# A change to a kernel

A Trainium2 kernel in raw Bass. Each change is traced through the code before it is run; then its result is given, and at the end why.

## The inputs

From the reference program:

~~~python
kernel_name = 'mk_prb_d1_jaxref_r8_7a434a'
_drawn_inputs = setup_inputs
def setup_inputs(seed: int=0):
    np.random.seed(seed)
    _w = jnp.asarray
    def _L0_attn_setup():
        import jax, jax.numpy as jnp
        import numpy as np
        B, N, D = (8, 128, 512)
        H = 8
        HEAD_DIM = D // H
        E = HEAD_DIM // H
        key = jax.random.key(seed)
        ks = jax.random.split(key, 7)
        s = 0.02
        return {'x': jax.random.normal(ks[0], (B, N, D), dtype=jnp.float32), 'Wqk_w': jax.random.normal(ks[1], (2 * HEAD_DIM, D), dtype=jnp.float32) * s, 'Wqk_b': jnp.zeros((2 * HEAD_DIM,), dtype=jnp.float32), 'Wv_w': jax.random.normal(ks[2], (HEAD_DIM, D), dtype=jnp.float32) * s, 'Wv_b': jnp.zeros((HEAD_DIM,), dtype=jnp.float32), 'Wo_w': jax.random.normal(ks[3], (D, HEAD_DIM), dtype=jnp.float32) * s, 'Wo_b': jnp.zeros((D,), dtype=jnp.float32)}
    _L0_attn_in = _L0_attn_setup()
    def _L0_ffn_setup():
        import jax, jax.numpy as jnp
        import numpy as np
        TOP_K = 2
        key = jax.random.key(seed)
        k0, k1, k2 = jax.random.split(key, 3)
        B, S, D, H, E = (4, 256, 512, 512, 8)
        sc = 1.0 / np.sqrt(D).astype(np.float32)
        x = jax.random.normal(k0, (B, S, D), dtype=jnp.float32)
        W_gate = jax.random.normal(k1, (D, E), dtype=jnp.float32) * sc
        b_gate = jnp.zeros((E,), dtype=jnp.float32)
        W_e = jax.random.normal(k2, (E, D, H), dtype=jnp.float32) * sc
        b_e = jnp.zeros((E, H), dtype=jnp.float32)
        return {'x': x, 'W_gate': W_gate, 'b_gate': b_gate, 'W_e': W_e, 'b_e': b_e}
    _L0_ffn_in = _L0_ffn_setup()
    _d = {'L0_attn_x': _L0_attn_in['x'], 'L0_attn_Wqk_w': _L0_attn_in['Wqk_w'], 'L0_attn_Wqk_b': _L0_attn_in['Wqk_b'], 'L0_attn_Wv_w': _L0_attn_in['Wv_w'], 'L0_attn_Wv_b': _L0_attn_in['Wv_b'], 'L0_attn_Wo_w': _L0_attn_in['Wo_w'], 'L0_attn_Wo_b': _L0_attn_in['Wo_b'], 'L0_ffn_W_gate': _L0_ffn_in['W_gate'], 'L0_ffn_b_gate': _L0_ffn_in['b_gate'], 'L0_ffn_W_e': _L0_ffn_in['W_e'], 'L0_ffn_b_e': _L0_ffn_in['b_e']}
    _x0 = _d['L0_attn_x']
    _d['L0_attn_x'] = jax.random.normal(jax.random.fold_in(jax.random.key(seed), 1), (4, 512, 512), dtype=_x0.dtype)
    del _x0
    return _d
def setup_inputs(seed=0):
    import zlib
    import numpy as np
    out = dict(_drawn_inputs(seed))
    spreads = {'L0_attn_Wqk_b': (0.0, 0.8),
     'L0_attn_Wv_b': (0.0, 0.8),
     'L0_attn_Wo_b': (0.0, 0.1),
     'L0_ffn_b_gate': (0.0, 0.1),
     'L0_ffn_b_e': (0.0, 0.1)}
    factors = {'L0_attn_Wqk_w': 8.0, 'L0_attn_Wv_w': 8.0, 'L0_attn_Wo_w': 8.0}
    for name, (base, spread) in spreads.items():
        noise = np.random.default_rng([zlib.crc32(name.encode()), seed]).standard_normal(out[name].shape)
        drawn = base * np.exp(spread * noise) if base else spread * noise
        out[name] = jnp.asarray(drawn.astype(out[name].dtype))
    for name, factor in factors.items():
        out[name] = (out[name] * factor).astype(out[name].dtype)
    return out
~~~

## The kernel

This version passes the check below. Parts that the changes do not touch are left out, as marked.

~~~python
from contextlib import ExitStack
import concourse.bass as bass
from concourse import mybir
F32 = mybir.dt.float32
F32R = mybir.dt.float32r
BF16 = mybir.dt.bfloat16
I32 = mybir.dt.int32
U32 = mybir.dt.uint32
ALU = mybir.AluOpType
ACT = mybir.ActivationFunctionType
AX = mybir.AxisListType
P = 128
B, N, D = 4, 512, 512
T = B * N
NT = T // P
KC = D // P
H, HE = 8, 8
HD = H * HE
G = 2
HG = H // G
NE, F = 8, 512
QT = N // P
NS = (2 * T + NE * (P - 1)) // P
NSE = NS + NS % 2
NC = 2 * NT
EPS = 1e-5
BY_128 = 1.5 * 2.0 ** 30
VC = HE + 1
V0 = 2 * HD
GC = V0 + H * VC
PW = GC + NE
RI = 6
RW = 5
RING = 3
GROUPS = ((0, 2), (2, 4), (4, 6), (6, 8), (8, 12), (12, 16))
# ... lines 36 to 45 left out
K_LAY, Q_LAY = (0, 1, 1, 1), (0, 2, 0, 2)
FREE_0, FREE_1 = NT, 2 * NT
SCORES_AT = 6, 22
assert SCORES_AT[0] + H * QT // 2 <= SCORES_AT[1] and SCORES_AT[1] + H * QT // 2 <= NS
FIRST_HALF, HALVES = 2, 48
UNREAD = 0
def attention_and_experts(nc, x, wqk, bqk, wv, bv, wo, bo, wg, bg, we, be, out):
    x_rows = x.rearrange("b n d -> (b n) d")
    out_rows = out.rearrange("b n d -> (b n) d")
    xn_dram = nc.dram_tensor("xn_rows", (T, D), F32).ap()
    y_dram = nc.dram_tensor("expert_rows", (NS * P, F), F32).ap()
    ctx = ExitStack()
    with ctx:
        def sb(name, shape, dt, where=ctx):
            return where.enter_context(nc.sbuf_tensor(name, shape, dt))
        def sem(name):
            return ctx.enter_context(nc.semaphore(name))
        ident = sb("ident", [P, P], F32)
        before = sb("before", [P, P], BF16)
# ... lines 65 to 69 left out
        bias_o = sb("bias_o", [P, D], F32)
        wo_hi = sb("wo_hi", [P, D], F32R)
        wo_lo = sb("wo_lo", [P, D], F32R)
        proj = sb("proj", [P, NT, PW], F32)
        slots_i = sb("slots_i", [P, 2, NT], I32)
# ... lines 75 to 85 stand in the diff
        rows_era.close()
        rout = ExitStack()
        hot_tile = sb("hot_tile", [P, NC, NSE], F32, rout)
        slot_p = sb("slot_p", [P, 2, NT, NE], F32, rout)
# ... lines 90 to 94 left out
        te_cmp = sb("te_cmp", [P, NS, NE], F32, rout)
        te_f = sb("te_f", [P, NS], F32, rout)
        slot_q = sb("slot_q", [P, 2, NC], F32, rout)
        rout.close()
        sb("row_in_place", [P, RI, D], F32)
        turned_era = ExitStack()
        t_hi = sb("t_hi", [P, 2, D], F32R, turned_era)
        t_lo = sb("t_lo", [P, 2, D], F32R, turned_era)
        turned_era.close()
        hot_row = sb("hot_row", [P, 3, 4, P], F32R)
        hot_val = sb("hot_val", [P, 3, 4, NSE], F32R)
        sb("hot_gap", [P, 4 * D - 12 * P - 12 * NSE], F32)
        sub = ExitStack()
# ... lines 108 to 113 left out
        bias_v = sb("bias_v", [P, HD], F32, sub)
        sub.close()
        lay_0 = sb("lay_0", [P, QT, G * P], F32)
        k_t0 = sb("k_t0", [P, G, N], F32R)
        q_t0 = sb("q_t0", [P, G, N], F32R)
        era = ExitStack()
        bias_e = sb("bias_e", [P, NE, F], F32, era)
# ... lines 121 to 131 stand in the diff
        q_t1 = sb("q_t1", [P, G, N], F32R)
        k_t2 = sb("k_t2", [P, G, N], F32R)
        q_t2 = sb("q_t2", [P, G, N], F32R)
        k_t3 = sb("k_t3", [P, G, N], F32R)
        q_t3 = sb("q_t3", [P, G, N], F32R)
# ... lines 137 to 142 stand in the diff
        ps_l = ctx.enter_context(nc.psum_tensor("ps_l", [P, 4, 512], F32))
        ps_r = ctx.enter_context(nc.psum_tensor("ps_r", [P, RING, 512], F32))
        ps_o = ctx.enter_context(nc.psum_tensor("ps_o", [P, 512], F32))
        ps_y, ps_t = ps_l[:, 0:2, :], ps_l[:, 2:4, :]
# ... lines 147 to 186 left out
        y_made = sem("y_made")
# ... lines 188 to 190 left out
        k_laid = [sem(f"k_laid{b}") for b in range(B)]
        q_laid = [sem(f"q_laid{b}") for b in range(B)]
        misc_filled = sem("misc_filled")
        freed_by_act = sem("freed_by_act")
        freed_by_dve = sem("freed_by_dve")
        scores_ready = sem("scores_ready")
        max_laid = sem("max_laid")
# ... lines 198 to 203 stand in the diff
        ya_in = [sem(f"ya_in{i}") for i in range(NT)]
        yb_in = [sem(f"yb_in{i}") for i in range(NT)]
        y_relu = sem("y_relu")
# ... lines 207 to 218 stand in the diff
                    35: [("q", 2, 0), ("q", 2, 1)]}.get(n, [])
        def batch_scores(b, first, count):
            return [("score", b, HG * (a // (HG * QT)) + a % HG, a // HG % QT) for a in range(first, first + count)]
        def tile_scores(n):
            for b in range(2):
                k = n - SCORES_AT[b]
                if 0 <= k < H * QT // 2 and k % 2 == 0:
                    return batch_scores(b, 2 * k, HG)
            return []
        def tile_maxima(n):
            for b in range(2):
                k = n - SCORES_AT[b]
                if 0 <= k < H * QT // 2:
                    return batch_scores(b, 2 * k, 2)
            return []
        def spread_scores():
            halves = [[] for t in range(2 * 2 * HG * B)]
            left = [("score", b, g * HG + j, i) for b in range(2, B) for g in range(G) for i in range(QT) for j in range(HG)]
            for k in range(HALVES):
                t = FIRST_HALF + k
                for n in range(2 * H * QT * k // HALVES, 2 * H * QT * (k + 1) // HALVES):
                    taken = [item[2] % HG for item in halves[t]] + [2 * (t % 2), 2 * (t % 2) + 1]
                    item = [item for item in left if item[2] % HG not in taken][0]
                    left.remove(item)
                    halves[t].append(item)
            return halves
        half_scores = spread_scores()
        TAIL = ("o", 0), ("o", 1), ("turn", 0), ("out", 0), ("out", 1), ("turn", 1), ("out", 2), ("out", 3)
        ring = [("k", 0, 0), ("k", 0, 1), ("q", 0, 0), ("q", 0, 1)]
        for n in range(NS):
            ring += tile_scores(n) + tile_jobs(n)
        for b in range(B):
# ... lines 251 to 253 left out
        in_tiles = 4 + sum(len(tile_scores(n) + tile_jobs(n)) for n in range(NS))
        in_bank = {item: n % (RING + 1) if n < in_tiles else (n - in_tiles) % RING for n, item in enumerate(ring)}
        user_before = {item: [other for other in ring[:n] if in_bank[other] == in_bank[item]][-1:] for n, item in enumerate(ring)}
        KEPT = ("k", "q", "max", "turn")
# ... lines 258 to 261 left out
        group_scores = {(b, g): [item for item in ring if item[0] == "score" and item[1] == b and item[2] // HG == g] for b in range(B) for g in range(G)}
        def ring_bank(item):
            return ps_r[:, in_bank[item], :] if in_bank[item] < RING else ps_o[:]
        def wait_kept(eng, item):
            if item[0] in KEPT:
                eng.wait_ge(freed_by_act, act_no[item] + 1)
            else:
                eng.wait_ge(freed_by_dve, dve_no[item] + 1)
# ... lines 270 to 272 left out
        def wait_filled(eng, job):
            eng.wait_ge(misc_filled, misc_no[job] + 1)
        def wait_tail(eng, kind, part):
            eng.wait_ge(misc_filled, len(misc_no) + TAIL.index((kind, part)) + 1)
        def logit_pair(half):
            return (ps_t, ps_y)[half]
        def tail_bank(i):
            return (ps_l[:, 2, :], ps_l[:, 3, :], ps_r[:, 2, :], ps_o[:])[i]
# ... lines 281 to 299 left out
        def lay_out(eng, step, steps, b, which):
            s, first, hi_at, lo_at, laid = ((0, 0.0, (2, 10), 18, q_laid[b]) if which == "q" else
                                            (1, 1.0, (2, 18), 10, k_laid[b]))
            exact = proj[:, QT * b:QT * (b + 1), 0:2 * HD].rearrange("p i (h e s) -> p i h e s", e=HE, s=2)[:, :, :, :, s]
            heads = lay[(Q_LAY if which == "q" else K_LAY)[b]][:].rearrange("p i (h c) -> p i h c", c=32)
            for at in hi_at:
                eng.tensor_copy(heads[:, :, :, at:at + HE].bitcast(F32R), exact).then_inc(step, 1)
            eng.memset(heads[:, :, :, 0:2], first).then_inc(step, 1)
            steps[0] += 3
            eng.wait_ge(step, steps[0])
            eng.tensor_tensor(heads[:, :, :, lo_at:lo_at + HE], exact, heads[:, :, :, hi_at[0]:hi_at[0] + HE],
                              ALU.subtract).then_inc(laid, 1)
        block = ctx.enter_context(nc.Block())
        @block.sync
        def _(sp):
# ... lines 315 to 347 left out
            sp.dma_start(bias_e[:], be.rearrange("(a e) h -> a e h", a=1).to_broadcast([P, NE, F])).then_inc(bias_e_in, 16)
# ... lines 349 to 353 left out
            def store(i):
                if i < NT - QT:
                    wait_kept(sp, ("out", i // QT, i % QT))
                else:
                    sp.wait_ge(res_made, i - (NT - QT) + 1)
                sp.dma_start(out_rows[i * P:(i + 1) * P, :], res[:, i % 4, :]).then_inc(res_out[i % 4], 16)
            sp.wait_ge(y_made, NS)
# ... lines 361 to 367 left out
        def _(pool):
            steps = [0]
            def link(ins):
                steps[0] += 1
                ins.then_inc(pool_step, 1)
                pool.wait_ge(pool_step, steps[0])
# ... lines 374 to 387 left out
            def root(g):
                ts = slice(*GROUPS[g])
                pool.wait_ge(var_ready, g + 1)
                link(pool.tensor_scalar(small[:, 0, ts], mv[:, ts, 1], EPS, None, ALU.add))
                pool.tensor_tensor(small[:, 2, ts], small[:, 0, ts], small[:, 4, ts], ALU.pow).then_inc(root_ready, 1)
            def pool_scales(g):
                ts = slice(*GROUPS[g])
                mean, d, r, a, s = mv[:, ts, 0], small[:, 0, ts], small[:, 2, ts], small[:, 1, ts], small[:, 3, ts]
                pool.wait_ge(var_ready, g + 1)
                link(pool.tensor_scalar(d, mv[:, ts, 1], EPS, None, ALU.add))
                link(pool.tensor_tensor(r, d, small[:, 4, ts], ALU.pow))
                link(pool.tensor_tensor(a, r, d, ALU.mult))
                link(pool.tensor_tensor(d, a, r, ALU.mult))
                link(pool.tensor_scalar(a, d, 0.5, -1.5, ALU.mult, ALU.add))
                link(pool.tensor_tensor(s, a, r, ALU.mult))
                pool.tensor_tensor(small[:, 6, ts], mean, s, ALU.mult).then_inc(norm_ready, 1)
                pool.tensor_scalar(small[:, 5, ts], s, -1.0, None, ALU.mult).then_inc(norm_ready, 1)
            def low_half(c):
# ... lines 406 to 408 left out
                cs = slice(2 * half, 2 * half + 2)
                pool.tensor_tensor(w_split[:, e, 1, cs, :], w_split[:, e, 1, cs, :].bitcast(F32), w_split[:, e, 0, cs, :].bitcast(F32),
                                   ALU.subtract).then_inc(w_lo_made, 1)
            for w in (wp_hi, wp_lo):
                pool.memset(v_columns(w[:])[:, :, :, HE].bitcast(F32), 0.0).then_inc(sums_ready, 1)
            pool.memset(bias_p[:, V0:GC].rearrange("p (h e) -> p h e", e=VC)[:, :, HE], float(HD) ** 0.5).then_inc(sums_ready, 1)
            link(pool.memset(small[:, 4, :], -0.5))
# ... lines 416 to 418 left out
            pool.tensor_copy(bias_p[:, V0:GC].rearrange("p (h e) -> p h e", e=VC)[:, :, 0:HE],
                             bias_v[:].rearrange("p (h e) -> p h e", e=HE)).then_inc(sums_ready, 1)
# ... lines 421 to 433 left out
            pool.tensor_scalar(bias_o[:], bias_o[:], 0.5, None, ALU.mult).then_inc(half_bias, 1)
# ... lines 435 to 443 left out
                pool.indirect_dma_start(row_in[:, n % RI, :], None, xn_dram,
                                        bass.IndirectOffsetOnAxis(ap=gather_i[:, n:n + 1], axis=0)).then_inc(rows_in[n % RI], 16)
            for n in range(RI):
                if n == 3:
# ... lines 448 to 454 stand in the diff
                    gather(n + RI)
                if n == FREE_0 - 1:
                    pool.wait_ge(y_made, FREE_0)
                    link(pool.memset(lay_1[:], 0.0))
# ... lines 459 to 467 left out
                    lay_out(pool, pool_step, steps, 2, "q")
                if n == 36:
                    wait_filled(pool, ("k", 2, 1))
# ... lines 471 to 476 stand in the diff
                pool.wait_ge(before_it[i], 16)
                pool.indirect_dma_start(acc[:, i, :], None, y_dram,
# ... lines 479 to 484 stand in the diff
                    add_rows(i - 2, 1, ya_in, yb_in)
        @block.scalar
        def _(act):
            def row(ap):
                return ap.rearrange("(a d) -> a d", a=1).to_broadcast([P, ap.shape[0]])
            act.dma_start(weight_buf(0), wqk).then_inc(weights_in, 16)
            act.dma_start(weight_buf(1)[0:HD], wv).then_inc(weights_in, 16)
            act.dma_start(gate_w[:], wg.rearrange("(c p) e -> p c e", p=P)).then_inc(gate_in, 16)
            act.dma_start(bias_p[:, 0:2 * HD], row(bqk)).then_inc(biases_in, 16)
            act.dma_start(bias_v[:], row(bv)).then_inc(biases_in, 16)
            act.dma_start(bias_p[:, GC:PW], row(bg)).then_inc(biases_in, 16)
            wo_src = wo.rearrange("(c p) k -> p c k", p=P)
            wo_dst = weight_buf(2).rearrange("p (c k) -> p c k", c=KC)
            act.dma_start(wo_dst[:, :, 0:HD], wo_src).then_inc(wo_in, 16)
            act.dma_start(wo_dst[:, :, HD:2 * HD], wo_src).then_inc(wo_in, 16)
            act.dma_start(bias_o[:], row(bo)).then_inc(bias_o_in, 16)
            act.wait_ge(consts_ready, 2)
            act.activation(small[:, 7, 0:1], eps_t[:], ACT.Exp)
            def split_w(c):
# ... lines 504 to 508 left out
                act.activation(w_split[:, e, 0, 2 * half:2 * half + 2, :], w_split[:, e, 1, 2 * half:2 * half + 2, :].bitcast(F32),
                               ACT.Copy).then_inc(w_hi_made, 1)
            def hi(i):
# ... lines 512 to 514 left out
                act.activation(t_hi[:, i % 2, :], ps_t[:, i % 2, :], ACT.Copy).then_inc(hi_made, 1)
            for i in range(NT):
# ... lines 517 to 521 left out
                act.activation(row_mid[:, i % 4, :], x_buf(i), ACT.Identity,
                               bias=small[:, 6, i:i + 1], scale=small[:, 5, i:i + 1]).then_inc(xn_made, 1)
                if i == 0:
                    act.wait_ge(weights_turned, 1)
                    act.activation(wp_hi[:, :, 0:V0], wp_ps[:, :, 0:V0], ACT.Copy).then_inc(weights_split, 1)
                    act.activation(v_columns(wp_hi[:])[:, :, :, 0:HE], wp_ps[:, :, V0:3 * HD].rearrange("p c (h e) -> p c h e", e=HE),
                                   ACT.Copy).then_inc(weights_split, 1)
                    act.wait_ge(gate_in, 16)
                    act.activation(wp_hi[:, :, GC:PW], gate_w[:], ACT.Copy).then_inc(weights_split, 1)
                if i >= 1:
                    hi(i - 1)
                if i == 4:
                    act.wait_ge(weights_turned, 2)
                    act.activation(wo_hi[:], ps_r[:, 2, :], ACT.Copy).then_inc(weights_split, 1)
# ... lines 536 to 540 left out
            act.activation(ramp_ps, ramp[:], ACT.Copy).then_inc(ramp_ready, 1)
            act.activation(lower_ps, lower[:], ACT.Copy).then_inc(ramp_ready, 1)
# ... lines 543 to 545 left out
            tiles = hot_tile[:].rearrange("p (r i) n -> p r i n", r=2)
            for i in range(NT):
# ... lines 548 to 550 left out
                act.activation(hot_val[:, g % 3].rearrange("p (r k) n -> p r k n", r=2)[:, :, k, :], tiles[:, :, i, :],
                               ACT.Copy, scale=token_f[:, i:i + 1]).then_inc(values_hot, 1)
            for c in range(NW + 4, NW + 6):
                split_w(c)
            def rows_high(n):
                act.wait_ge(rows_turned, n + 1)
                if n >= 2:
                    act.wait_ge(y_made, n - 1)
                act.activation(t_hi[:, n % 2, :], ps_t[:, n % 2, :], ACT.Copy).then_inc(rows_hi, 1)
# ... lines 560 to 562 left out
            def keep(kind, b, g):
                job = (kind, b, g)
                wait_filled(act, job)
                if kind == "k":
                    if b == 2:
                        act.wait_ge(y_made, FREE_1)
                    dst = k_t[b][:, g, :]
                elif kind in ("q", "max"):
                    dst = q_t[b][:, g, :]
                else:
                    if b >= 1:
                        wait_filled(act, ("out", b - 1, QT - 1))
                    dst = o_t[:]
                act.activation(dst, ring_bank(job), ACT.Copy).then_inc(freed_by_act, 1)
            for job in ring[0:4]:
                keep(*job)
            for n in range(NS + 1):
                if n < NS:
                    rows_high(n)
                if n == 1:
                    for c in range(NW + 6, 2 * NE):
                        split_w(c)
                if n >= 1:
# ... lines 586 to 596 stand in the diff
                    for half in range(2):
                        act.wait_ge(logits_ready, 2 * n + half + 1)
                        if half == 0 and n >= 2:
                            act.wait_ge(pv_done, n - 1)
                        act.activation(probs[:, n % 2, 2 * half:2 * half + 2, :], logit_pair(half), ACT.Exp).then_inc(exp_done, 1)
                        if half == 0:
                            for job in unit_jobs(b, u):
# ... lines 604 to 617 stand in the diff
                act.activation(o_t[:, halves[part]], ps_y[:, part, halves[part]], ACT.Copy).then_inc(o_kept, 1)
        @block.vector
        def _(dve):
            steps = [0]
            def link(ins):
                steps[0] += 1
                ins.then_inc(dve_step, 1)
                dve.wait_ge(dve_step, steps[0])
            def moments(i):
                x_landed(dve, i)
                link(dve.bn_stats(stats[:, i % 4, :], x_buf(i)))
                dve.bn_aggr(mv[:, i, :], stats[:, i % 4, :]).then_inc(dve_step, 1)
                steps[0] += 1
            def variance(g):
                ts = slice(*GROUPS[g])
                dve.wait_ge(dve_step, steps[0])
                dve.tensor_scalar(ps_o[:, ts], mv[:, ts, 1], EPS, None, ALU.add).then_inc(var_ready, 1)
            ENDS = {end - 1 for first, end in GROUPS[2:]}
            def later_moments(i):
                x_landed(dve, i)
                link(dve.bn_stats(stats[:, i % 4, :], x_buf(i)))
                dve.bn_aggr(mv[:, i, :], stats[:, i % 4, :]).then_inc(var_ready if i in ENDS else dve_step, 1)
                steps[0] += i not in ENDS
            def scales(g):
                ts = slice(*GROUPS[g])
                r, mean = small[:, 2, ts], mv[:, ts, 0]
                d, a, c, s = (ps_o[:, k * NT:(k + 1) * NT][:, ts] for k in range(4))
                dve.wait_ge(var_ready, g + 1)
                dve.wait_ge(root_ready, g + 1)
                link(dve.scalar_tensor_tensor(out=a, in0=r, scalar=-0.5, in1=d, op0=ALU.mult, op1=ALU.mult))
                link(dve.scalar_tensor_tensor(out=c, in0=r, scalar=1.0, in1=a, op0=ALU.mult, op1=ALU.mult))
                link(dve.scalar_tensor_tensor(out=s, in0=c, scalar=1.5, in1=r, op0=ALU.add, op1=ALU.mult))
                dve.scalar_tensor_tensor(out=small[:, 6, ts], in0=mean, scalar=-1.0, in1=s,
                                         op0=ALU.mult, op1=ALU.mult).then_inc(norm_ready, 1)
                dve.tensor_copy(small[:, 5, ts], s).then_inc(norm_ready, 1)
            def low(i):
# ... lines 654 to 656 left out
                dve.tensor_tensor(t_lo[:, i % 2, :], ps_t[:, i % 2, :], t_hi[:, i % 2, :].bitcast(F32),
                                  ALU.subtract).then_inc(lo_made, 1)
            def keep_proj(i):
# ... lines 660 to 663 left out
                dve.tensor_tensor(proj[:, i, :], ps_y[:, i % 2, 0:PW], bias_p[:], ALU.add).then_inc(proj_kept, 1)
            def top(i):
                dve.wait_ge(proj_kept, i + 1)
                logits = proj[:, i, GC:PW]
                link(dve.max(top_v[:, i, :], logits))
                dve.max_index(top_i[:, i, :], top_v[:, i, :], logits).then_inc(dve_step, 1)
# ... lines 670 to 679 left out
            dve.tensor_tensor(wp_lo[:, :, 0:V0], wp_ps[:, :, 0:V0], wp_hi[:, :, 0:V0].bitcast(F32), ALU.subtract).then_inc(weights_split, 1)
            dve.tensor_tensor(v_columns(wp_lo[:])[:, :, :, 0:HE], wp_ps[:, :, V0:3 * HD].rearrange("p c (h e) -> p c h e", e=HE),
                              v_columns(wp_hi[:])[:, :, :, 0:HE].bitcast(F32), ALU.subtract).then_inc(weights_split, 1)
            dve.wait_ge(gate_in, 16)
            dve.wait_ge(weights_split, 5)
            dve.tensor_tensor(wp_lo[:, :, GC:PW], gate_w[:], wp_hi[:, :, GC:PW].bitcast(F32),
                              ALU.subtract).then_inc(weights_split, 1)
# ... lines 687 to 689 left out
            for i in range(NT):
# ... lines 691 to 698 left out
                if i == 4:
                    dve.wait_ge(weights_split, 7)
                    dve.tensor_tensor(wo_lo[:], ps_r[:, 2, :], wo_hi[:].bitcast(F32), ALU.subtract).then_inc(weights_split, 1)
            top_f = ps_o[:, 0:2 * NT].rearrange("p (r i) -> p r i", r=2)
            def choose(first, end, chosen):
                ts = slice(first, end)
# ... lines 705 to 708 left out
                dve.tensor_tensor(chosen, pick[:, 0, ts], pick[:, 1, ts], ALU.add).then_inc(mask_ready, 1)
# ... lines 710 to 727 left out
            dve.tensor_tensor(hot_tile[:], ramp_ps[:, 0:NSE].unsqueeze(1).to_broadcast([P, NC, NSE]),
                              slot_q[:, 1, :].unsqueeze(2).to_broadcast([P, NC, NSE]), ALU.is_equal).then_inc(tiles_hot, 1)
            link(dve.scalar_tensor_tensor(out=slot_q[:, 0, :], in0=slot_q[:, 1, :], scalar=-float(P), in1=slot_f.rearrange("p r i -> p (r i)"),
                                          op0=ALU.mult, op1=ALU.add))
            for g in range(NT // 2):
                if g >= 3:
                    dve.wait_ge(hot_used, g - 2)
                rows = slot_q[:, 0, :].rearrange("p (r i) -> p r i", r=2)[:, :, 2 * g:2 * g + 2]
                dve.tensor_tensor(hot_row[:, g % 3].rearrange("p (r k) c -> p r k c", r=2),
                                  ramp_ps.unsqueeze(1).unsqueeze(1).to_broadcast([P, 2, 2, P]),
                                  rows.unsqueeze(3).to_broadcast([P, 2, 2, P]), ALU.is_equal).then_inc(hot_ready, 1)
            dve.wait_ge(tokens_found, 1)
            dve.tensor_copy(gather_i[:], ps_y[:, 1, 0:NS]).then_inc(gather_ready, 1)
            link(dve.scalar_tensor_tensor(out=ecol[:, 2, :], in0=ecol[:, 1, :], scalar=-BY_128, in1=ecol[:, 0, :], op0=ALU.add, op1=ALU.add))
            link(dve.tensor_scalar(ecol[:, 3, :], ecol[:, 2, :], 1.0 / P, None, ALU.mult))
            dve.tensor_copy(slots_i[:], slot_f).then_inc(dve_step, 1)
            steps[0] += 1
            link(dve.tensor_tensor(te_cmp[:], ecol[:, 3:4, :].to_broadcast([P, NS, NE]),
                                   ramp_ps[:, 0:NS].unsqueeze(2).to_broadcast([P, NS, NE]), ALU.is_le))
            link(dve.tensor_reduce(te_f[:], te_cmp[:], AX.X, ALU.add))
            dve.tensor_scalar(expert_i[:], te_f[:], float(NE - 1), None, ALU.min).then_inc(experts_known, 1)
            def late_low(c):
# ... lines 750 to 752 left out
                cs = slice(2 * half, 2 * half + 2)
                dve.tensor_tensor(w_split[:, e, 1, cs, :], w_split[:, e, 1, cs, :].bitcast(F32), w_split[:, e, 0, cs, :].bitcast(F32),
                                  ALU.subtract).then_inc(w_lo_made, 1)
            dve.wait_ge(w_lo_made, NW)
            late_low(NW)
            def rows_low(n):
                dve.wait_ge(rows_hi, n + 1)
                dve.tensor_tensor(t_lo[:, n % 2, :], ps_t[:, n % 2, :], t_hi[:, n % 2, :].bitcast(F32),
                                  ALU.subtract).then_inc(rows_lo, 1)
            dve.wait_ge(experts_known, 1)
            dve.wait_ge(bias_e_in, 16)
            def maximum(item):
# ... lines 765 to 768 left out
                dve.tensor_reduce(row_max[:, b % 2, h, i:i + 1], ring_bank(item), AX.X, ALU.max).then_inc(freed_by_dve, 1)
            def lay_max(b, g):
# ... lines 771 to 773 left out
                heads = lay[Q_LAY[b]][:].rearrange("p i (h c) -> p i h c", c=32)[:, :, HG * g:HG * (g + 1), :]
                link(dve.tensor_scalar(heads[:, :, :, 0].bitcast(F32R), mx, -1.0, None, ALU.mult))
                dve.scalar_tensor_tensor(out=heads[:, :, :, 1], in0=mx, scalar=-1.0, in1=heads[:, :, :, 0],
                                         op0=ALU.mult, op1=ALU.subtract).then_inc(max_laid, 1)
            for n in range(NS + 1):
                if n < NS:
# ... lines 780 to 782 left out
                if n >= 1:
                    e = dve.value_load(expert_i[0:1, n - 1:n], min_val=0, max_val=NE - 1)
                    dve.wait_ge(y_made, n)
# ... lines 786 to 788 left out
                                      ALU.add).then_inc(y_biased, 1)
                    if NW + 2 + n < 2 * NE:
                        late_low(NW + 2 + n)
                    for item in tile_maxima(n - 1):
# ... lines 793 to 812 stand in the diff
                dve.wait_ge(yb_in[n], 16)
                if n >= 4:
                    dve.wait_ge(res_out[n % 4], 16 * (n // 4))
                wait_filled(dve, job)
                dve.tensor_tensor(res[:, n % 4, :], ring_bank(job), acc[:, n, :], ALU.add).then_inc(freed_by_dve, 1)
# ... lines 818 to 824 stand in the diff
                for u in range(2 * HG):
                    for half in range(2):
                        for item in half_scores[2 * (2 * HG * b + u) + half]:
                            maximum(item)
                            if item == group_scores[item[1], item[2] // HG][-1]:
                                lay_max(item[1], item[2] // HG)
                        if half == 0:
# ... lines 832 to 847 stand in the diff
                n = QT * (B - 1) + i
                dve.wait_ge(yb_in[n], 16)
                dve.wait_ge(res_out[n % 4], 16 * (n // 4))
                wait_tail(dve, "out", i)
                dve.tensor_tensor(res[:, n % 4, :], tail_bank(i), acc[:, n, :], ALU.add).then_inc(res_made, 1)
        @block.tensor
        def _(pe):
            def unread_ones(count):
                for _ in range(count):
                    pe.matmul(ps_r[:, 2, :], ones[:], ones[:].unsqueeze(1).to_broadcast([P, KC, P]), start=True, stop=True)
# ... lines 858 to 860 left out
            for c in range(KC):
                pe.transpose(ps_r[:, c // 2, (c % 2) * 256:(c % 2) * 256 + P], weight_buf(0)[:, c * P:(c + 1) * P], ident[:])
                mm = pe.transpose(ps_r[:, c // 2, (c % 2) * 256 + P:(c % 2) * 256 + P + HD], weight_buf(1)[0:HD, c * P:(c + 1) * P],
                                  ident[0:HD, 0:HD])
            mm.then_inc(weights_turned, 1)
            unread_ones(2)
            def turn(i):
# ... lines 868 to 870 left out
                for c in range(KC):
                    mm = pe.transpose(ps_t[:, i % 2, c * P:(c + 1) * P], row_mid[:, i % 4, c * P:(c + 1) * P], ident[:])
                mm.then_inc(turned, 1)
            def project(i):
# ... lines 875 to 882 left out
                for c in range(KC):
                    ks = slice(c * P, (c + 1) * P)
                    for a, w in ((t_hi, wp_hi), (t_hi, wp_lo), (t_lo, wp_hi)):
                        mm = pe.matmul(ps_y[:, i % 2, 0:PW], a[:, i % 2, ks], w[:, c, :], start=(n == 0), stop=(n == 3 * KC - 1))
                        n += 1
                mm.then_inc(projected, 1)
            for i in range(NT):
                turn(i)
# ... lines 891 to 893 left out
                if i == 3:
                    pe.wait_ge(wo_in, 32)
                    for c in range(KC):
                        mm = pe.transpose(ps_r[:, 2, c * P:(c + 1) * P], weight_buf(2)[:, c * P:(c + 1) * P], ident[:])
                    mm.then_inc(weights_turned, 1)
            project(NT - 1)
            def fill(kind, b, g):
                job = (kind, b, g)
                wait_bank(pe, job)
                bank = ring_bank(job)
                if kind in ("k", "q", "max"):
                    if kind == "k":
                        pe.wait_ge(k_laid[b], 1)
                    elif kind == "q":
                        pe.wait_ge(q_laid[b], 1)
                    else:
                        pe.wait_ge(max_laid, 2 * b + g + 1)
                    src = lay[(K_LAY if kind == "k" else Q_LAY)[b]]
# ... lines 912 to 922 stand in the diff
                    wait_kept(pe, ("turn", b, 0))
                    ts = slice(g * P, (g + 1) * P)
                    pe.matmul(bank, o_t[:, ts], wo_hi[:], start=True, stop=False)
                    mm = pe.matmul(bank, o_t[:, ts], wo_lo[:], start=False, stop=True)
                mm.then_inc(misc_filled, 1)
            def scores(item):
                kind, b, h, i = item
                g, rows = h // HG, slice(32 * (h % HG), 32 * (h % HG) + 32)
# ... lines 931 to 934 left out
                pe.matmul(ring_bank(item), q_t[b][rows, g, i * P:(i + 1) * P], k_t[b][rows, g, :], start=True, stop=True).then_inc(scores_ready, 1)
            def logits(b, u, half):
                g, kt = divmod(u, QT)
# ... lines 938 to 940 left out
                elif half == 1:
                    pe.wait_ge(y_biased, NS)
# ... lines 943 to 945 left out
                if kt == 0 and half == 0:
                    wait_kept(pe, ("max", b, g))
                for k in range(2):
                    j = 2 * half + k
                    rows = slice(32 * j, 32 * j + 32)
                    mm = pe.matmul(logit_pair(half)[:, k, :], k_t[b][rows, g, kt * P:(kt + 1) * P], q_t[b][rows, g, :], start=True, stop=True)
                mm.then_inc(logits_ready, 1)
            def values(b, u):
                g, kt = divmod(u, QT)
                n = 2 * HG * b + u
# ... lines 956 to 966 stand in the diff
                    pe.matmul(ps_t[:, 1, 0:columns], wo_hi[:, 0:P], wo_hi[:, 0:columns], start=True, stop=True)
            unread(2)
            pe.wait_ge(mask_ready, 2)
            counts = ps_y[:, 0, 0:(NT + 1) * NE].rearrange("p (i e) -> p i e", e=NE)
            last = NT - 1
            pe.matmul(counts[:, :, :], before[:], mask[:, :, :], start=True, stop=False)
            for i in range(last):
                behind = NT - i
                pe.matmul(counts[:, i + 1:NT + 1, :], ones[:], mask[:, i:i + 1, :].to_broadcast([P, behind, NE]), start=False, stop=False)
            unread(2)
            pe.wait_ge(mask_ready, 3)
            pe.matmul(counts[:, last, :], before[:], mask_last[:, 0, :], start=False, stop=False)
            mm = pe.matmul(counts[:, NT, :], ones[:], mask_last[:, 0, :], start=False, stop=True)
            mm.then_inc(counted, 1)
            unread(12)
            for job in ring[0:2]:
                fill(*job)
            unread(4)
            for c in range(NC):
# ... lines 986 to 989 left out
                mm = pe.matmul(ps_y[:, 1, 0:NSE], hot_row[:, at[0], at[1], :], hot_val[:, at[0], at[1], :], start=(c == 0), stop=(c == NC - 1))
                if c % 4 == 3 and c < NC - 1:
                    mm.then_inc(hot_used, 1)
                    unread(1 if c // 4 < 4 else 0, D // 2)
            mm.then_inc(tokens_found, 1)
            for job in ring[2:4]:
                fill(*job)
            unread(10)
            def turn_rows(n):
# ... lines 999 to 1001 left out
                for c in range(KC):
                    mm = pe.transpose(ps_t[:, n % 2, c * P:(c + 1) * P], row_in[:, n % RI, c * P:(c + 1) * P], ident[:])
                mm.then_inc(rows_turned, 1)
            pe.wait_ge(experts_known, 1)
            turn_rows(0)
            for n in range(NS):
                last = max(1, min(n, NE - 1))
                e = pe.value_load(expert_i[0:1, n:n + 1], min_val=0, max_val=last)
                if n + 1 < NS:
# ... lines 1011 to 1019 left out
                for c in range(KC):
                    ks = slice(c * P, (c + 1) * P)
                    for a, w in ((t_hi, 0), (t_hi, 1), (t_lo, 0)):
                        rhs = w_split[:, 0:last + 1, w, c, :][:, bass.ds(e, 1), :].rearrange("p a h -> p (a h)")
                        mm = pe.matmul(ps_y[:, n % 2, :], a[:, n % 2, ks], rhs, start=(k == 0), stop=(k == 3 * KC - 1))
                        k += 1
                mm.then_inc(y_made, 1)
                for item in tile_scores(n):
                    scores(item)
                for job in tile_jobs(n):
                    fill(*job)
            pe.wait_ge(rows_lo, NS)
            for b in range(B):
                for u in range(2 * HG):
# ... lines 1034 to 1037 left out
                    for job in unit_jobs(b, u):
                        fill(*job)
                    logits(b, u, 1)
                    for item in half_scores[2 * n + 1]:
                        scores(item)
                    if n >= 1:
                        values(*divmod(n - 1, 2 * HG))
# ... lines 1045 to 1061 stand in the diff
                mm.then_inc(misc_filled, 1)
_INS = ['L0_attn_x', 'L0_attn_Wqk_w', 'L0_attn_Wqk_b', 'L0_attn_Wv_w', 'L0_attn_Wv_b', 'L0_attn_Wo_w', 'L0_attn_Wo_b',
        'L0_ffn_W_gate', 'L0_ffn_b_gate', 'L0_ffn_W_e', 'L0_ffn_b_e']
_OUTS = [((B, N, D), 'float32')]
# ... lines 1066 to 1082 left out
~~~

## The check

Each version is built for the chip and then run in the instruction-level simulator with its race detector on. The run must end, and the outputs must be finite and agree with the reference within bounds. A version can fail by a data race, a semaphore race, a deadlock, NaN or inf, wrong values, a read of memory that it has not written, or a refusal by the build. The simulator fills memory that was never written with NaN and refuses most reads of bytes that still belong to an earlier tile.

## Change 1, to the kernel above

~~~diff
--- before.py
+++ after.py
@@ -75,11 +75,16 @@
         gather_i = sb("gather_i", [P, NS], I32)
         expert_i = sb("expert_i", [P, NS], I32)
         row_mid = sb("row_mid", [P, 4, D], F32)
-        top_v = sb("top_v", [P, NT, 8], F32)
-        top_i = sb("top_i", [P, NT, 8], U32)
-        stats = sb("stats", [P, 4, 6], F32)
-        mv = sb("mv", [P, NT, 2], F32)
-        small = sb("small", [P, 8, NT], F32)
+        chosen_era = ExitStack()
+        top_v = sb("top_v", [P, NT, 8], F32, chosen_era)
+        top_i = sb("top_i", [P, NT, 8], U32, chosen_era)
+        stats = sb("stats", [P, 4, 6], F32, chosen_era)
+        mv = sb("mv", [P, NT, 2], F32, chosen_era)
+        small = sb("small", [P, 8, NT], F32, chosen_era)
+        chosen_era.close()
+        v_first_0 = sb("v_first_0", [P, HG, 2 * VC], F32)
+        v_second_0 = sb("v_second_0", [P, QT, HG, 2 * VC], F32)
+        sb("chosen_gap", [P, 2 * NT * 8 + 4 * 6 + NT * 2 + 8 * NT - (1 + QT) * HG * 2 * VC], F32)
         row_max = sb("row_max", [P, 2, H, QT], F32)
         rows_era = ExitStack()
         row_in = sb("row_in", [P, RI, D], F32, rows_era)
@@ -121,11 +126,11 @@
         w_split = sb("w_split", [P, NE, 2, KC, F], F32R, era)
         era.close()
         res = sb("res", [P, 4, D], F32)
-        o_sum = sb("o_sum", [P, 2, N], F32)
+        o_sum = sb("o_sum", [P, N], F32)
         o_tok = sb("o_tok", [P, QT, P], F32)
         o_exact = sb("o_exact", [P, QT, HD], F32)
-        o_inv = sb("o_inv", [P, QT, HG], F32)
-        sb("bias_gap", [P, NE * F - 4 * D - 2 * N - QT * P - QT * HD - QT * HG], F32)
+        o_inv = sb("o_inv", [P, QT, HG, G], F32)
+        sb("bias_gap", [P, NE * F - 4 * D - N - QT * P - QT * HD - QT * H], F32)
         lay_1 = sb("lay_1", [P, QT, G * P], F32)
         lay_2 = sb("lay_2", [P, QT, G * P], F32)
         k_t1 = sb("k_t1", [P, G, N], F32R)
@@ -137,6 +142,8 @@
         probs = sb("probs", [P, 2, HG, N], F32)
         o_t = sb("o_t", [P, N], F32R)
         acc = sb("acc", [P, NT, D], F32)
+        v_first = sb("v_first", [P, B - 1, HG, 2 * VC], F32)
+        v_second = sb("v_second", [P, NT - QT, HG, 2 * VC], F32)
         lay = [lay_0, lay_1, lay_2]
         k_t = [k_t0, k_t1, k_t2, k_t3]
         q_t = [q_t0, q_t1, q_t2, q_t3]
@@ -198,6 +205,7 @@
         logits_ready = sem("logits_ready")
         exp_done = sem("exp_done")
         pv_done = sem("pv_done")
+        values_wide = sem("values_wide")
         o_kept = sem("o_kept")
         o_laid = sem("o_laid")
         acc_in = [sem(f"acc_in{i}") for i in range(NT)]
@@ -207,12 +215,16 @@
         half_bias = sem("half_bias")
         res_made = sem("res_made")
         res_out = [sem(f"res_out{s}") for s in range(4)]
+        def first_values(b):
+            return v_first[:, b - 1] if b else v_first_0[:]
+        def second_values(b):
+            return v_second[:, QT * (b - 1):QT * b] if b else v_second_0[:]
         def unit_jobs(b, u):
             plan = {(0, 0): [("max", 1, 1)], (0, 1): [("k", 3, 0)], (0, 2): [("k", 3, 1)], (0, 3): [("q", 3, 0)], (0, 4): [("q", 3, 1)],
                     (1, 0): [("max", 2, 0)], (2, 0): [("max", 2, 1)], (2, 5): [("max", 3, 0)], (3, 2): [("max", 3, 1)]}.get((b, u), [])
-            last = {2: [("o", b - 1, 1)], 3: [("turn", b - 1, 0)], 4: [("out", b - 1, 0)], 5: [("out", b - 1, 1)],
+            last = {2: [("o", b - 1, 0)], 3: [("turn", b - 1, 0)], 4: [("out", b - 1, 0)], 5: [("out", b - 1, 1)],
                     6: [("out", b - 1, 2)], 7: [("out", b - 1, 3)]}.get(u, [])
-            return plan + (last if b >= 1 else []) + ([("o", b, 0)] if u == 6 else [])
+            return plan + (last if b >= 1 else [])
         def tile_jobs(n):
             return {15: [("max", 0, 0)], 19: [("k", 1, 0), ("k", 1, 1)],
                     21: [("q", 1, 0), ("q", 1, 1)], 23: [("max", 0, 1)], 31: [("max", 1, 0)], 33: [("k", 2, 0), ("k", 2, 1)],
@@ -448,7 +460,16 @@
                     pool.wait_ge(experts_known, 1)
                 gather(n)
             pool.wait_ge(half_bias, 1)
+            def widen(b):
+                tiles = slice(QT * b, QT * (b + 1))
+                heads = proj[:, tiles, V0:GC].rearrange("p i (g j e) -> p i g j e", g=G, e=VC)
+                pool.tensor_copy(first_values(b)[:, :, 0:VC], heads[:, 0, 0]).then_inc(values_wide, 1)
+                pool.tensor_copy(second_values(b)[:, :, :, VC:2 * VC], heads[:, :, 1]).then_inc(values_wide, 1)
             for n in range(NS):
+                if n == 10:
+                    pool.memset(v_first_0[:, :, VC:2 * VC], 0.0).then_inc(values_wide, 1)
+                    pool.memset(v_second_0[:, :, :, 0:VC], 0.0).then_inc(values_wide, 1)
+                    widen(0)
                 pool.wait_ge(y_relu, n + 1)
                 pool.tensor_tensor(row_mid[:, n % 4, :], row_mid[:, n % 4, :], bias_o[:], ALU.add).then_inc(y_done, 1)
                 if n + RI < NS:
@@ -471,6 +492,10 @@
                     lay_out(pool, pool_step, steps, 3, "k")
             wait_filled(pool, ("max", 1, 1))
             lay_out(pool, pool_step, steps, 3, "q")
+            pool.wait_ge(y_made, NS)
+            pool.memset(v_first[:, :, :, VC:2 * VC], 0.0).then_inc(values_wide, 1)
+            pool.memset(v_second[:, :, :, 0:VC], 0.0).then_inc(values_wide, 1)
+            widen(1)
             for s in range(4):
                 pool.wait_ge(y_out[s], 16 * ((NS - s + 3) // 4))
             def add_rows(i, r, before_it, landed):
@@ -479,6 +504,8 @@
                                         bass.IndirectOffsetOnAxis(ap=slots_i[:, r, i:i + 1], axis=0),
                                         compute_op=ALU.add).then_inc(landed[i], 16)
             for i in range(NT + 2):
+                if i in (6, 12):
+                    widen(i // 6 + 1)
                 if i < NT:
                     add_rows(i, 0, acc_in, ya_in)
                 if i >= 2:
@@ -586,11 +613,11 @@
                     relu(n - 1)
                     for job in tile_jobs(n - 1):
                         keep(*job)
-            def keep_o(b, g):
-                act.wait_ge(pv_done, 2 * HG * b + HG * (g + 1))
-                if 2 * b + g >= 2:
-                    wait_filled(act, ("o", b - 1, g))
-                act.activation(o_sum[:, g, :], ps_o[:], ACT.Copy).then_inc(o_kept, 1)
+            def keep_o(b):
+                act.wait_ge(pv_done, 2 * HG * (b + 1))
+                if b >= 1:
+                    wait_filled(act, ("o", b - 1, 0))
+                act.activation(o_sum[:], ps_o[:], ACT.Copy).then_inc(o_kept, 1)
             for b in range(B):
                 for u in range(2 * HG):
                     n = 2 * HG * b + u
@@ -604,14 +631,12 @@
                                 if job[0] in KEPT:
                                     keep(*job)
                     if u == 0 and b >= 1:
-                        keep_o(b - 1, 1)
-                    if u == HG:
-                        keep_o(b, 0)
+                        keep_o(b - 1)
             halves = [slice(N // 2 * part, N // 2 * (part + 1)) for part in range(2)]
             act.wait_ge(pv_done, 2 * HG * B)
-            wait_filled(act, ("o", B - 2, 1))
+            wait_filled(act, ("o", B - 2, 0))
             for part in range(2):
-                act.activation(o_sum[:, 1, halves[part]], ps_o[:, halves[part]], ACT.Copy).then_inc(o_kept, 1)
+                act.activation(o_sum[:, halves[part]], ps_o[:, halves[part]], ACT.Copy).then_inc(o_kept, 1)
             wait_filled(act, ("out", B - 2, QT - 1))
             for part in range(2):
                 wait_tail(act, "turn", part)
@@ -793,20 +818,24 @@
                         maximum(item)
                         if item == group_scores[item[1], item[2] // HG][-1]:
                             lay_max(item[1], item[2] // HG)
-            def lay_o(b, g):
-                job = ("o", b, g)
+            def lay_sums(bank, ts):
+                count = ts.stop - ts.start
+                sums = bank.rearrange("p (i j c) -> p i j c", j=HG, c=32)[:, ts, :, 0:G * VC].rearrange("p i j (g e) -> p i j g e", g=G)
+                exact = o_exact[:, ts].rearrange("p i (g j e) -> p i g j e", g=G, e=HE)
+                link(dve.reciprocal(o_inv[:, ts], sums[:, :, :, :, HE]))
+                link(dve.tensor_tensor(exact[:, :, 0], sums[:, :, :, 0, 0:HE],
+                                       o_inv[:, ts, :, 0].unsqueeze(3).to_broadcast([P, count, HG, HE]), ALU.mult))
+                return dve.tensor_tensor(exact[:, :, 1], sums[:, :, :, 1, 0:HE],
+                                         o_inv[:, ts, :, 1].unsqueeze(3).to_broadcast([P, count, HG, HE]), ALU.mult)
+            def lay_o(b):
+                job = ("o", b, 0)
                 wait_filled(dve, job)
-                sums = ring_bank(job).rearrange("p (i j c) -> p i j c", j=HG, c=32)
-                if b >= 1 and g == 0:
+                if b >= 1:
                     wait_filled(dve, ("turn", b - 1, 0))
-                link(dve.reciprocal(o_inv[:], sums[:, :, :, HE]))
-                cs = slice(g * HG * HE, (g + 1) * HG * HE)
-                exact = o_exact[:, :, cs].rearrange("p i (j e) -> p i j e", e=HE)
-                dve.tensor_tensor(exact, sums[:, :, :, 0:HE], o_inv[:].unsqueeze(3).to_broadcast([P, QT, HG, HE]), ALU.mult).then_inc(freed_by_dve, 1)
+                lay_sums(ring_bank(job), slice(0, QT)).then_inc(freed_by_dve, 1)
                 wait_kept(dve, job)
-                link(dve.tensor_copy(o_tok[:, :, cs].bitcast(F32R), o_exact[:, :, cs]))
-                dve.tensor_tensor(o_tok[:, :, HD + g * HG * HE:HD + (g + 1) * HG * HE], o_exact[:, :, cs],
-                                  o_tok[:, :, cs], ALU.subtract).then_inc(o_laid, 1)
+                link(dve.tensor_copy(o_tok[:, :, 0:HD].bitcast(F32R), o_exact[:]))
+                dve.tensor_tensor(o_tok[:, :, HD:2 * HD], o_exact[:], o_tok[:, :, 0:HD], ALU.subtract).then_inc(o_laid, 1)
             def result(b, i):
                 n = QT * b + i
                 job = ("out", b, i)
@@ -818,7 +847,7 @@
             def serve(jobs):
                 for kind, b, g in jobs:
                     if kind == "o":
-                        lay_o(b, g)
+                        lay_o(b)
                     elif kind == "out":
                         result(b, g)
             for b in range(B):
@@ -832,16 +861,10 @@
                             serve(unit_jobs(b, u))
             def lay_half(piece):
                 wait_tail(dve, "o", piece)
-                tiles = range(QT // 2 * piece, QT // 2 * (piece + 1))
-                ts = slice(tiles[0], tiles[-1] + 1)
-                cs = slice(HG * HE, 2 * HG * HE)
-                sums = ps_r[:, piece, :].rearrange("p (i j c) -> p i j c", j=HG, c=32)
-                exact = o_exact[:, :, cs].rearrange("p i (j e) -> p i j e", e=HE)
-                link(dve.reciprocal(o_inv[:, ts], sums[:, ts, :, HE]))
-                link(dve.tensor_tensor(exact[:, ts], sums[:, ts, :, 0:HE], o_inv[:, ts].unsqueeze(3).to_broadcast([P, QT // 2, HG, HE]), ALU.mult))
-                link(dve.tensor_copy(o_tok[:, ts, cs].bitcast(F32R), o_exact[:, ts, cs]))
-                dve.tensor_tensor(o_tok[:, ts, HD + HG * HE:HD + 2 * HG * HE], o_exact[:, ts, cs], o_tok[:, ts, cs],
-                                  ALU.subtract).then_inc(o_laid, 1)
+                ts = slice(QT // 2 * piece, QT // 2 * (piece + 1))
+                link(lay_sums(ps_r[:, piece, :], ts))
+                link(dve.tensor_copy(o_tok[:, ts, 0:HD].bitcast(F32R), o_exact[:, ts]))
+                dve.tensor_tensor(o_tok[:, ts, HD:2 * HD], o_exact[:, ts], o_tok[:, ts, 0:HD], ALU.subtract).then_inc(o_laid, 1)
             for piece in range(2):
                 lay_half(piece)
             for i in range(QT):
@@ -912,11 +935,11 @@
                     for i in range(QT):
                         mm = pe.transpose(bank[:, i * P:(i + 1) * P], src[:, i, g * P:(g + 1) * P], ident[:])
                 elif kind == "o":
-                    pe.wait_ge(o_kept, 2 * b + g + 1)
+                    pe.wait_ge(o_kept, b + 1)
                     for i in range(QT):
-                        mm = pe.transpose(bank[:, i * P:(i + 1) * P], o_sum[:, g, i * P:(i + 1) * P], ident[:])
+                        mm = pe.transpose(bank[:, i * P:(i + 1) * P], o_sum[:, i * P:(i + 1) * P], ident[:])
                 elif kind == "turn":
-                    pe.wait_ge(o_laid, 2 * b + 2)
+                    pe.wait_ge(o_laid, b + 1)
                     for i in range(QT):
                         mm = pe.transpose(bank[:, i * P:(i + 1) * P], o_tok[:, i, :], ident[:])
                 else:
@@ -956,11 +979,19 @@
                 pe.wait_ge(exp_done, 2 * (n + 1))
                 if n == 0:
                     wait_kept(pe, [item for item in ring if in_bank[item] == RING][-1])
-                elif kt == 0:
-                    pe.wait_ge(o_kept, 2 * b + g)
+                elif u == 0:
+                    pe.wait_ge(o_kept, b)
+                if u == 0:
+                    pe.wait_ge(values_wide, 2 * (b + 2 if b else 2))
                 for j in range(HG):
-                    mm = pe.matmul(ps_o[32 * j:32 * j + VC, :], proj[:, QT * b + kt, V0 + (g * HG + j) * VC:V0 + (g * HG + j + 1) * VC], probs[:, n % 2, j, :],
-                                   start=(kt == 0), stop=(kt == QT - 1))
+                    if g == 1:
+                        values_of = second_values(b)[:, kt, j, :]
+                    elif kt == 0:
+                        values_of = first_values(b)[:, j, :]
+                    else:
+                        values_of = proj[:, QT * b + kt, V0 + j * VC:V0 + (j + 1) * VC]
+                    rows = slice(32 * j, 32 * j + (VC if g == 0 and kt > 0 else 2 * VC))
+                    mm = pe.matmul(ps_o[rows, :], values_of, probs[:, n % 2, j, :], start=(u == 0), stop=(u == 2 * HG - 1))
                 mm.then_inc(pv_done, 1)
             def unread(count, columns=D):
                 for _ in range(count):
@@ -1045,17 +1076,17 @@
             values(B - 1, 2 * HG - 1)
             for kind, part in TAIL:
                 if kind == "o":
-                    pe.wait_ge(o_kept, 2 * B + part)
+                    pe.wait_ge(o_kept, B + part)
                     pe.wait_ge(freed_by_act, len(act_no))
                     pe.wait_ge(freed_by_dve, len(dve_no))
                     for i in range(QT // 2 * part, QT // 2 * (part + 1)):
-                        mm = pe.transpose(ps_r[:, part, i * P:(i + 1) * P], o_sum[:, 1, i * P:(i + 1) * P], ident[:])
+                        mm = pe.transpose(ps_r[:, part, i * P:(i + 1) * P], o_sum[:, i * P:(i + 1) * P], ident[:])
                 elif kind == "turn":
-                    pe.wait_ge(o_laid, 2 * B + part)
+                    pe.wait_ge(o_laid, B + part)
                     for i in range(QT // 2 * part, QT // 2 * (part + 1)):
                         mm = pe.transpose(ps_y[:, part, i * P:(i + 1) * P], o_tok[:, i, :], ident[:])
                 else:
-                    pe.wait_ge(o_kept, 2 * B + 2 + part // 2)
+                    pe.wait_ge(o_kept, B + 2 + part // 2)
                     ts = slice(part * P, (part + 1) * P)
                     pe.matmul(tail_bank(part), o_t[:, ts], wo_hi[:], start=True, stop=False)
                     mm = pe.matmul(tail_bank(part), o_t[:, ts], wo_lo[:], start=False, stop=True)
~~~

### Trace

1. Hunks in order.
- SBUF 75: top_v, top_i, stats, mv, small go into chosen_era, which closes; v_first_0, v_second_0 and chosen_gap take the same bytes.
- SBUF 121: o_sum loses its group axis, o_inv gains G, bias_gap is recomputed.
- SBUF 137: v_first and v_second are added after acc.
- New semaphore values_wide; first_values and second_values; unit_jobs drops one "o" job per batch.
- Pool: widen, called at n == 10, after the tile loop, and at i = 6 and 12.
- ACT: keep_o(b) once per batch; the tail copies one group's width.
- DVE: lay_sums, lay_o(b), lay_half.
- PE: counts for o_kept and o_laid; values() accumulates both groups in ps_o over eight units.

2. Sizes. The old five tensors hold 128 + 128 + 24 + 32 + 128 = 440 words. The new two hold 72 + 288 = 360, and the gap is 80, so row_max keeps its address. bias region: 2048 + 512 + 512 + 256 + 32 = 3360 of 4096 words, gap 736, positive. After the bias region, w_split spans 8*2*4*512 = 32768 words. Over it lie lay_1 and lay_2 (2048), six k/q tiles (6144), probs (4096), o_t (512), acc (8192) and the new 216 + 864 words: 22072 in all. So v_first and v_second stay inside w_split's bytes and no space is added.

3. Is the overlay at n == 10 early for top_v, top_i, stats, mv or small? The words written are 0..359: all of top_v to mv and small rows 0 to 2. Pool has passed `pool.wait_ge(y_relu, n + 1)` with n = 9, so ten expert tiles were made. These need `pe.wait_ge(experts_known, 1)`, which DVE increments after the routing chain that used the moments and the top values. ACT's bias and scale rows 5 and 6 are not overwritten. Some routing readers are in left-out lines; what is printed puts them before experts_known on DVE or before the first expert tile.

4. Is v_first (batches 1 to 3) written over live weights? The Pool lines follow `pool.wait_ge(y_made, NS)`, and the last reader of w_split is the matmul that carries y_made. That closes it.

5. Does the shared accumulation in ps_o hold? For u = 0, start=True writes rows 32j to 32j+17 with values and zeros. For u = 1..3 nine rows are added, for u = 4..7 eighteen rows with zeros in the first nine. Each j is its own quadrant, and the Trainium skill's PSUM page states that a first matmul clears bits over its bank and the quadrants it writes, so the four starts do not disturb one another. Group 0 is not touched by group 1's zeros. The result layout "(g e)" at c = 0..17 agrees with lay_sums. M = 18 with operands in SBUF fp32 is legal as the nine-wide form was.

6. o_kept counts. keep_o(0..2) give 1, 2, 3; the tail halves 4 and 5; the o_t copies 6 and 7. PE waits b + 1 for the ring jobs, 4 and 5 for the tail "o", 6 and 7 for "out". values(b, 0) waits b, which is met by keep_o(b-1). ACT reaches keep_o(b-1) in unit 8b after both exponentials; it waits pv_done 8b, incremented by values(b-1, 7), which PE issues in unit 8b before it needs o_kept. No cycle.

7. o_laid: lay_o for b = 0, 1, 2 gives 1..3, lay_half 4 and 5; "turn" waits b + 1, and the tail waits 4 and 5. o_tok is overwritten only after `wait_filled(dve, ("turn", b - 1, 0))`. o_sum is overwritten after `wait_filled(act, ("o", b - 1, 0))`. In lay_sums each tensor_tensor has one PSUM input, and shapes are [P, count, 4, 8] on both sides. Each dependent step is linked.

8. values_wide, the new guard. Increments on Pool, in order: n == 10 gives two memsets and two copies, total 4. After the tile loop the memsets of v_first and v_second give 5 and 6; widen(1) gives 7 and 8. At i = 6 widen(2) gives 9 and 10; at i = 12 widen(3) gives 11 and 12.
The wait is `pe.wait_ge(values_wide, 2 * (b + 2 if b else 2))`, which parses as (b + 2) if b else 2. So b = 0 waits 4, b = 1 waits 6, b = 2 waits 8, b = 3 waits 10.
- b = 0: 4 covers the four writes.
- b = 1: 6 covers only the memsets; widen(1) needs 8.
- b = 2: 8 covers widen(1); widen(2) needs 10.
- b = 3: 10 covers widen(2); widen(3) needs 12.
Every batch after the first waits for one pair too few.

9. Does another chain order widen(1) before values(1, 0)? PE issues values(1, 0) in unit n = 9, that is (1, 1). Its waits are exp_done, o_kept >= 1 and values_wide >= 6. The latest earlier Pool results that PE takes are k_laid[3] and q_laid[3], incremented by lay_out before the memsets. The Pool work after widen(1) is add_rows, whose landed semaphores reach DVE in result(0, i), served from unit (1, 4) on, later than the read. ACT's keeps and exponentials take nothing from Pool after that point. So `pool.tensor_copy(first_values(b)[:, :, 0:VC], ...)` for b = 1 and PE's read of first_values(1) in unit (1, 1) have no ordering; the same holds for second_values(1) in the first group-1 unit, (1, 4).

10. Batch 2, for completeness. result(0, 3) at (1, 7) waits yb_in[3], started by Pool at i = 5, while widen(2) stands at i = 6. result(1, 0), which waits yb_in[4] from i = 6, is served at (2, 4), after values(2, 0) at unit (2, 1). Unordered too.

11. Could the finding turn up as something else? In time, Pool runs widen(1) right after the memsets, when y_made is full and y_out is not yet awaited, while PE still has most of batch 0's units to do. So the data are probably in place, and neither NaN nor wrong values is expected from batch 1. The missing order stands on every schedule, which is what a race detector reports. The increments of values_wide all come from one engine in order, so a semaphore race is not the natural label.

12. Weighing: sizes, overlays, accumulation and the o_kept and o_laid counts close. The wait on values_wide is two short for b = 1, 2 and 3, and no other path orders Pool's copies before PE's weight reads. The forecast is a data race on v_first at batch 1, between the Pool copy and the PE matmul; a read of unwritten bytes is the less likely form.

Verdict before the run: it fails with a data race (chance of passing: 5 in 100).

### Result

The version failed with a data race.

~~~text
RaceCondition: Single-core race (core 0)
READ(v_first) without proper synchronization with prior op WRITE(v_first) which is Pool instruction #186, but this READ is only synchronized with Pool instructions through #185.
Prior Instruction I-678 :  PL TensorCopy out=[dt.float32@v_first_set:[[216, 128], [18, 4], [1, 9]]] in=[dt.float32@proj_set+960:[[3328, 128], [1, 36]]]  update:S[values_wide]++1
Current Instruction I-6906 :  PE Matmult wait:S[values_wide]>=6 out=[dt.float32@ps_o_set:[[512, 18], [1, 512]]] in=[dt.float32@probs_set:[[4096, 128], [1, 512]], dt.float32@v_first_set:[[216, 128], [1, 18]]] start_tensor_calc=True stop_tensor_calc=False tile_size=(128, 32) tile_position=(0, 0) 
~~~

## Trying a fix

Steps 8 and 9 found this. The matmul I-6906 carries `wait:S[values_wide]>=6`, which stops at Pool #185, the second memset; the copy I-678, Pool #186, makes count 7 and its partner 8. One repair adds one pair for b = 1, 2 and 3.

~~~diff
--- before.py
+++ after.py
@@ -983,5 +983,5 @@
                     pe.wait_ge(o_kept, b)
                 if u == 0:
-                    pe.wait_ge(values_wide, 2 * (b + 2 if b else 2))
+                    pe.wait_ge(values_wide, 2 * (b + 3 if b else 2))
                 for j in range(HG):
                     if g == 1:
~~~

The waits become 4, 8, 10 and 12, the totals after widen(0) to widen(3), so each batch's first read follows both copies. The new risk is a deadlock: PE now needs Pool past i = 6 and i = 12. The printed waits on that path are DMA landings, and none needs a later batch's values, though the loads of acc are left out. The other counts close in the trace; a hidden fault in batches 1 to 3 remains possible. Chance of passing: 90 in 100.

The patched version passed the check.

The pass confirms the thresholds 8, 10 and 12 and shows no second fault and no deadlock; the patched version was not run on a chip. The patch cures the fault and keeps the whole change. Each new wait ends at the second copy of its own `widen(b)`. The read at `u == 0` needs only the first copy, so the batch waits for the second, which it reads from `u == 4` on, a little early and for nothing else. Batches 2 and 3 were mended by the same expression, and the code shows no other place to mend.

## Why change 1 failed

The rule that decides the case comes from the code's counts and the message: a wait for at least a count orders only the increments up to that count, so, where nothing else orders the writes before the read, the threshold has to reach the total after the last write that the reader needs.

Before the change the tensor engine read `proj` directly in every unit. There was no Pool copy between the two, and so no such count to get wrong.

A chip is exposed as well. The Trainium skill's architecture page says engines run in parallel and synchronize only through semaphores, and calls unsynchronized access to one memory a real hazard. Pool would probably be ahead in time, but nothing ensures it (not run).

The trace in hindsight. Step 8 decided it, and its totals hold. Step 9 found no other path for batch 1's first read, which the message bears out.

Step 9 has one false place: "in the first group-1 unit, (1, 4)". By the count it uses for `first_values(1)`, unit (1, 1), `values(1, 4)` is issued in unit (1, 5), since PE calls `values(*divmod(n - 1, 2 * HG))`. That comes after the unit that serves `result(0, 0)`, so "the same holds" for `second_values(1)` was not shown. The message names only `v_first`.

Step 3 rested partly on left-out routing readers; the patched version keeps that overlay and passes. Step 11's timing is a guess.

To carry over. When one cumulative semaphore counts several writes of one producer, list the increments in order, one-off memsets included. Check each consumer's threshold against the total after the last write it needs, unless another wait already orders that write.
